# Planning stage: double-buffered run totals and bases, with the conversions moved to the Scalar engine

A Trainium2 kernel in raw Bass, reviewed for correctness before it was run.

## The reference

~~~python
import numpy as np
import jax
import jax.numpy as jnp
def _softmax(x, axis=-1):
    return jax.nn.softmax(x, axis=axis)
def _gelu(x):
    return jax.nn.gelu(x, approximate=True)
def _silu(x):
    return jax.nn.silu(x)
def _sigmoid(x):
    return jax.nn.sigmoid(x)
def _layernorm(x, axis=-1, eps=1e-05):
    m = jnp.mean(x, axis=axis, keepdims=True)
    v = jnp.var(x, axis=axis, keepdims=True)
    return (x - m) / jnp.sqrt(v + eps)
def _scatter_add(tgt, idx, src, axis=0):
    return tgt.at[idx].add(src)
def _segment_sum(src, seg, n):
    return jax.ops.segment_sum(src, seg, n)
kernel_name = 'mk_gnn_resnorm_d1_gnn_r8_3e2c7a'
def setup_inputs(seed: int=0):
    np.random.seed(seed)
    _w = jnp.asarray
    def _rec_inputs():
        import jax
        import jax.numpy as jnp
        _gk = jax.random.key(seed)
        x = -0.000202 + 1 * jax.random.normal(jax.random.fold_in(_gk, 1), (12500, 128), jnp.float32)
        _s = jax.random.randint(jax.random.fold_in(_gk, 2), (200000,), 0, 12500, jnp.int32)
        _d = jax.random.randint(jax.random.fold_in(_gk, 3), (200000,), 0, 12500, jnp.int32)
        _loop = jnp.arange(12500, dtype=jnp.int32)
        src = jnp.concatenate([_s, _d, _loop])
        dst = jnp.concatenate([_d, _s, _loop])
        _o = jnp.argsort(dst, stable=True)
        src = src[_o]
        dst = dst[_o]
        return (x, src, dst)
    x, src, dst = _rec_inputs()
    def _L0_gnn_setup():
        import jax, jax.numpy as jnp
        import numpy as np
        N_NODES = 6250
        N_EDGES = 100000
        DIM = 128
        ATTN_DIM = 64
        key = jax.random.key(seed)
        ks = jax.random.split(key, 8)
        X = jax.random.normal(ks[0], (N_NODES, DIM), dtype=jnp.float32)
        edge_index = jax.random.randint(ks[1], (2, N_EDGES), 0, N_NODES, dtype=jnp.int64)
        s = 1.0 / np.sqrt(DIM)
        sa = 1.0 / np.sqrt(ATTN_DIM)
        Wq = jax.random.uniform(ks[2], (DIM, ATTN_DIM), jnp.float32, -s, s)
        Wk = jax.random.uniform(ks[3], (DIM, ATTN_DIM), jnp.float32, -s, s)
        Wphi = jax.random.uniform(ks[4], (ATTN_DIM,), jnp.float32, -sa, sa)
        Wy_w = jax.random.uniform(ks[5], (DIM, DIM), jnp.float32, -s, s)
        Wy_b = jax.random.uniform(ks[6], (DIM,), jnp.float32, -s, s)
        We = jax.random.uniform(ks[7], (ATTN_DIM, DIM), jnp.float32, -sa, sa)
        return {'X': X, 'edge_index': edge_index, 'Wq': Wq, 'Wk': Wk, 'Wphi': Wphi, 'Wy_w': Wy_w, 'Wy_b': Wy_b, 'We': We}
    _L0_gnn_all = _L0_gnn_setup()
    _L0_gnn_in = {k: v for k, v in _L0_gnn_all.items() if k in ('Wq', 'Wk', 'Wphi', 'Wy_w', 'Wy_b', 'We')}
    del _L0_gnn_all
    return {'x': x, 'src': src, 'dst': dst, 'L0_gnn_Wq': _L0_gnn_in['Wq'], 'L0_gnn_Wk': _L0_gnn_in['Wk'], 'L0_gnn_Wphi': _L0_gnn_in['Wphi'], 'L0_gnn_Wy_w': _L0_gnn_in['Wy_w'], 'L0_gnn_Wy_b': _L0_gnn_in['Wy_b'], 'L0_gnn_We': _L0_gnn_in['We']}
def reference(x, src, dst, L0_gnn_Wq, L0_gnn_Wk, L0_gnn_Wphi, L0_gnn_Wy_w, L0_gnn_Wy_b, L0_gnn_We):
    import jax
    import jax.numpy as jnp
    def _L0_gnn_ref(X, edge_index, Wq, Wk, Wphi, Wy_w, Wy_b, We):
        import jax, jax.numpy as jnp
        import numpy as np
        N_NODES = 6250
        N_EDGES = 100000
        DIM = 128
        ATTN_DIM = 64
        N = X.shape[0]
        src, dst = (edge_index[0], edge_index[1])
        q = (X @ Wq)[src]
        k = (X @ Wk)[dst]
        e = jnp.tanh(q + k)
        scores = e @ Wphi
        scores = scores - jnp.max(scores)
        exp_scores = jnp.exp(scores)
        denom = jax.ops.segment_sum(exp_scores, src, num_segments=N)
        alpha = exp_scores / (denom[src] + 1e-09)
        vy = (X @ Wy_w + Wy_b)[dst]
        ve = e @ We
        msg = alpha[:, None] * (vy + ve)
        out = jax.ops.segment_sum(msg, src, num_segments=N)
        return out
    edge_index = jnp.stack([src, dst])
    x = _layernorm(x + _L0_gnn_ref(x, edge_index, L0_gnn_Wq, L0_gnn_Wk, L0_gnn_Wphi, L0_gnn_Wy_w, L0_gnn_Wy_b, L0_gnn_We), axis=-1)
    return x
_drawn_inputs = setup_inputs
def setup_inputs(seed=0):
    import zlib
    import numpy as np
    out = dict(_drawn_inputs(seed))
    spreads = {}
    factors = {}
    for name, (base, spread) in spreads.items():
        noise = np.random.default_rng([zlib.crc32(name.encode()), seed]).standard_normal(out[name].shape)
        drawn = base * np.exp(spread * noise) if base else spread * noise
        out[name] = jnp.asarray(drawn.astype(out[name].dtype))
    for name, factor in factors.items():
        out[name] = (out[name] * factor).astype(out[name].dtype)
    return out
~~~

## The kernel before

This version passed the check below.

Parts that the change does not touch are left out, as marked.

~~~python
import concourse.bass as bass
from concourse import mybir
from contextlib import ExitStack
PARTS = 128
COLS = 64
UNIT = 4
PAIR = 2
UNITS_PER_PAIR = PAIR * PARTS // UNIT
UNITS_PER_ROW = COLS // UNIT
UNITS_PER_TILE = PARTS // UNIT
CHUNK = 16
PAIRS_PER_CHUNK = CHUNK // PAIR
LOOSE_BOUND = 30.0
FAR = 65536.0
SKIP = float(1 << 21)
class Counter:
    def __init__(self, sem):
        self.sem, self.value = sem, 0
    def add(self, by):
        self.value += by
        return (self, self.value)
class Queue:
# ... lines 23 to 40 left out
def gnn_program(nc, x, src, dst, Wq, Wk, Wphi, Wy_w, Wy_b, We, out):
    f32, i32, u32 = mybir.dt.float32, mybir.dt.int32, mybir.dt.uint32
    bf16, f16 = mybir.dt.bfloat16, mybir.dt.float16
    ALU, ACT, AX = mybir.AluOpType, mybir.ActivationFunctionType, mybir.AxisListType
    N, D = x.shape
    E = src.shape[0]
    A = Wq.shape[1]
    NB = -(-N // PARTS)
    LAST = N - (NB - 1) * PARTS
    NT = -(-E // PARTS)
    EW = E // PARTS
    EREST = E - EW * PARTS
    ROW = A + D
    SUMS = D + A + 1
    SLOT = ROW + A + 1
    TPG = min(NT, PARTS * COLS // PARTS, (PARTS * COLS - NB * (UNIT - 1)) // PARTS)
    NG = -(-NT // TPG)
# ... lines 58 to 60 left out
    NP = -(-max_pairs // PAIRS_PER_CHUNK) * PAIRS_PER_CHUNK
    NTS = NP * PAIR
    LU = NTS * UNITS_PER_TILE
    MAPC = 16
    assert NP <= PARTS * MAPC and N + 1 < 1 << 14 and NB * (UNIT - 1) < PARTS * COLS // 2
    NBL = 8
    NBH = -(-NB // NBL)
    assert TPG * NBL <= 512
    PB = 512 // NB
    GB = 4
    table = nc.dram_tensor("table", (N + 1, ROW), f32).ap()
    slist = nc.dram_tensor("sorted_list", (LU, UNIT), i32).ap()
    ctx = ExitStack()
    with ctx:
        def scope():
            return ExitStack()
        def sb(where, name, shape, dt):
            return where.enter_context(nc.sbuf_tensor(name, shape, dt))
        def sem(name):
            return Counter(ctx.enter_context(nc.semaphore(name)))
        bank = [ctx.enter_context(nc.psum_tensor(f"bank{i}", [PARTS, 512], f32)) for i in range(8)]
# ... lines 82 to 101 left out
        Q = {k: Queue() for k in ("sync", "gpsimd", "vector", "scalar", "tensor")}
        SP, PO, VE, AC, PE = (Q[k] for k in ("sync", "gpsimd", "vector", "scalar", "tensor"))
        po, ve, ac, pe = sem("pool_done"), sem("vector_done"), sem("scalar_done"), sem("tensor_done")
        fence_sems = {k: sem(f"fence_{k}") for k in Q}
        def V(build, *waits):
            return VE.put(build, [(ve, ve.value), *waits] if ve.value else waits, ve)
        def fence():
            for k, q in Q.items():
# ... lines 110 to 135 left out
        ZU = max(z for z in range(1, 65) if LU // PARTS % z == 0)
# ... lines 137 to 139 left out
        MANY = 1 << 20
        pads = None
        if EREST:
            VE.put(lambda e: e.memset(srcs[:, EW:NT], MANY), (), ve)
            pads = VE.put(lambda e: e.memset(dsts[:, EW:NT], 0), (), ve)
        for t_, a_ in ((srcs, src), (dsts, dst)):
            SP.put(lambda e, t_=t_, a_=a_: e.dma_start(t_[:, 0:EW], a_[0:EW * PARTS].rearrange("(p c) -> p c", p=PARTS)), (), el, 16)
# ... lines 147 to 153 left out
        tabx = sem("table_x_written")
        PO.put(lambda e: e.iota(row1[:, :], [[1, PARTS]], base=1, channel_multiplier=0,
                                allow_small_or_imprecise_dtypes=True), (), po)
        PO.put(lambda e: e.iota(part[:, :], [[0, 1]], base=1, channel_multiplier=1,
                                allow_small_or_imprecise_dtypes=True), (), po)
        iotas = PO.put(lambda e: e.iota(row1c[:, :, :], [[1, PARTS], [0, CHUNK]], base=1, channel_multiplier=0,
                                        allow_small_or_imprecise_dtypes=True), (), po)
        V(lambda e: e.tensor_scalar(identf[:, :], row1[:, :], part[:, :], None, ALU.is_equal), iotas)
        V(lambda e: e.tensor_scalar(identb[:, :], row1[:, :], part[:, :], None, ALU.is_equal))
        V(lambda e: e.tensor_scalar(before[:, :], row1[:, :], part[:, :], None, ALU.is_gt))
        V(lambda e: e.scalar_tensor_tensor(before_far[:, :], identf[:, :], FAR, before[:, :], ALU.mult, ALU.add))
        V(lambda e: e.memset(ones[:, :], 1.0))
        V(lambda e: e.memset(onesf[:, :], 1.0))
        V(lambda e: e.tensor_reduce(BOUND, phi[:, :], AX.X, ALU.add, apply_absolute_value=True), loaded)
        V(lambda e: e.tensor_scalar(NSHIFT, BOUND, -1.0, None, ALU.mult))
        V(lambda e: e.tensor_scalar(passes[:, :], BOUND[0:1, :], LOOSE_BOUND, 1.0, ALU.is_ge, ALU.add))
        consts = (ve, ve.value)
        V(lambda e: e.memset(row0[:, :], 0.0))
        V(lambda e: e.tensor_scalar(row0[:, 0:A], phi[0:1, :], 0.0, 60.0, ALU.is_lt, ALU.mult))
        row0_made = V(lambda e: e.tensor_scalar(row0[:, 0:A], row0[:, 0:A], -30.0, None, ALU.add))
        tab0 = sem("table_row_0_written")
        SP.put(lambda e: e.dma_start(table[0:1, :], row0[:, :]), (row0_made,), tab0, 16)
# ... lines 176 to 179 left out
        def zero_list():
            AC.put(lambda e: e.dma_start(slist.rearrange("(p r a) u -> p r (a u)", p=PARTS, a=ZU), spread(zeros[:, :], LU // PARTS // ZU, ZU * UNIT)),
                   (zeroed,), lz, 16)
        TX = 4
        def table_x(i):
            r0, r1 = N * i // TX, N * (i + 1) // TX
            if r1 > r0:
                AC.put(lambda e: e.dma_start(table[1 + r0:1 + r1, A:ROW], x[r0:r1, :]), (), tabx, 16)
        PO.put(lambda e: e.iota(rowt[:, :, :], [[1, max(NBH, NBL)], [0, TPG]], base=0, channel_multiplier=0,
                                allow_small_or_imprecise_dtypes=True), (), po)
        rows = PO.put(lambda e: e.iota(rowbc[:, :, :], [[1, NB], [0, CHUNK]], base=0, channel_multiplier=0,
                                       allow_small_or_imprecise_dtypes=True), (), po)
        S_ = srcs[:, :]
        D_ = dsts[:, :]
        tmp = sortd[:, :, :].rearrange("p g e -> p (g e)")[:, 0:NT]
        a = V(lambda e: e.tensor_scalar(tmp, S_, 7, None, ALU.logical_shift_right), (el, el.value))
        blk_made = AC.put(lambda e: e.activation(blk[:, :], tmp, ACT.Copy), (a,), ac)
        high = rec_lo[:, :].bitcast(i32)
        a = VE.put(lambda e: e.tensor_scalar(high, tmp, NBL.bit_length() - 1, None, ALU.logical_shift_right), (a,), ve)
        hi_made = AC.put(lambda e: e.activation(blk_hi[:, :], high, ACT.Copy), (a,), ac)
        V(lambda e: e.tensor_scalar(tmp, tmp, NBL - 1, None, ALU.bitwise_and), blk_made)
        lo_made = V(lambda e: e.tensor_copy(blk_lo[:, :], tmp))
        parts_made = (hi_made, lo_made)
        V(lambda e: e.tensor_scalar(S_, S_, PARTS - 1, None, ALU.bitwise_and))
        a = AC.put(lambda e: e.activation(D_, D_, ACT.Copy, scale=256.0, bias=257.0), some((el, el.value), pads), ac)
        V(lambda e: e.tensor_tensor(D_, D_, S_, ALU.add), a)
        a = V(lambda e: e.tensor_scalar(tmp, D_, 11, None, ALU.logical_shift_right))
        AC.put(lambda e: e.activation(rec_hi[:, :], tmp, ACT.Copy), (a,), ac)
        a = V(lambda e: e.tensor_scalar(D_, D_, 2047, None, ALU.bitwise_and))
        AC.put(lambda e: e.activation(rec_lo[:, :], D_, ACT.Copy), (a, hi_made), ac)
        V(lambda e: e.memset(starts[:, :, 0:1], 0.0))
        COUNT, TURNED = [bank[4], bank[5]], [bank[6], bank[7]]
        c_ = {}
        short = V(lambda e: e.memset(counts[:, NG - 1, :], 0.0)) if g_tiles[-1] < TPG else None
        def count_onehots(g):
            k, T, a = g % 3, g_tiles[g], g * TPG
            for hot_, number, n in ((hoth, blk_hi, NBH), (hotl, blk_lo, NBL)):
                c_["hot", g] = VE.put(lambda e, h=hot_, b=number, n=n: e.tensor_tensor(
                    h[:, k, :, 0:T], spread(b[:, a:a + T], n, T), rowt[:, 0:n, 0:T], ALU.is_equal),
                    some(c_.get(("count", g - 3)), rows, *parts_made), ve)
        def count_tiles(g):
            k, T, C = g % 3, g_tiles[g], COUNT[g % 2]
            for t in range(T):
                c_["count", g] = PE.put(lambda e, t=t: e.matmul(C[0:NBH, t * NBL:(t + 1) * NBL], hoth[:, k, :, t], hotl[:, k, :, t], start=True, stop=True),
                                        some(c_["hot", g], c_.get(("tiles", g - 2))), pe)
            c_["tiles", g] = AC.put(lambda e: e.activation(tiles_of[:, g % 2, 0:T * NBL], C[0:NBH, 0:T * NBL], ACT.Copy),
                                    some(c_["count", g], c_.get(("turned", g - 2))), ac)
        def count_turn(g):
            T, C = g_tiles[g], TURNED[g % 2]
            tv = tiles_of[:, g % 2, 0:T * NBL].rearrange("h (t l) -> h l t", l=NBL)
            for l in range(NBL):
                c_["turned", g] = PE.put(lambda e, l=l: e.matmul(C[0:T, l * NBH:(l + 1) * NBH], tv[:, l, :], identb[0:NBH, 0:NBH], start=True, stop=True),
                                         some(c_["tiles", g], c_.get(("counts", g - 2)), consts), pe)
            c_["counts", g] = AC.put(lambda e: e.activation(counts[0:T, g, :].rearrange("t (h l) -> t h l", l=NBL),
                                                            C[0:T, 0:NBL * NBH].rearrange("t (l h) -> t h l", h=NBH), ACT.Copy),
                                     some(c_["turned", g], short), ac)
        xl = [sem(f"x_loaded_{i}") for i in range(2)]
        ks = [sem(f"k_stored_{i}") for i in range(2)]
        q3v = q3[:, :].rearrange("p (b s f) -> p b s f", s=3, f=A)
        NQ = -(-NB // GB)
        n_ = {}
        def q_split(i):
            b0 = i * GB
            n = min(GB, NB - b0)
            return i % 2, b0, n, n if b0 + n < NB or LAST == PARTS else n - 1
        def node_load(i):
            s, b0, n, whole = q_split(i)
            waits = some(n_.get(("turn", i - 2)))
            if whole < n:
                waits = [VE.put(lambda e: e.memset(xin[:, s, whole, :], 0.0), waits, ve)]
            if whole:
                n_["load", i] = SP.put(lambda e: e.dma_start(
# ... lines 252 to 255 left out
        def node_turn(i):
            s, b0, n, whole = q_split(i)
            X = bank[s]
            for j in range(n):
                n_["turn", i] = PE.put(lambda e, j=j: e.transpose(X[:, j * PARTS:(j + 1) * PARTS], xin[:, s, j, :], identf[:, :]),
                                       some(n_["load", i], n_.get(("xT", i - 2)), consts), pe)
            n_["xT", i] = AC.put(lambda e: e.activation(xT[:, s, 0:n * PARTS], X[:, 0:n * PARTS], ACT.Copy),
                                 some(n_["turn", i], n_.get(("kq", i - 2))), ac)
        def node_product(i):
            s, b0, n, whole = q_split(i)
            B_ = bank[2 + s]
            for j in range(n):
                n_["kq", i] = PE.put(lambda e, j=j: e.matmul(B_[:, j * 2 * A:(j + 1) * 2 * A], xT[:, s, j * PARTS:(j + 1) * PARTS],
                                                             wkq[:, :], start=True, stop=True),
                                     some(n_["xT", i], n_.get(("kq_out", i - 2)), loaded), pe)
            kq = B_[:, 0:n * 2 * A].rearrange("p (b c) -> p b c", c=2 * A)
            n_["kq_out", i] = AC.put(lambda e: e.activation(kst[:, s, 0:n, :], kq, ACT.Copy),
                                     some(n_["kq", i], n_.get(("k_stored", i - 2)), n_.get(("q", i - 2))), ac)
            for w0, w, r in [(0, whole, PARTS)] * (whole > 0) + [(whole, 1, LAST)] * (whole < n):
                r0 = 1 + (b0 + w0) * PARTS
                n_["k_stored", i] = AC.put(lambda e, w0=w0, w=w, r=r, r0=r0: e.dma_start(
                    table[r0:r0 + (w - 1) * PARTS + r, 0:A].rearrange("(b p) f -> p b f", p=r),
                    kst[0:r, s, w0:w0 + w, 0:A]), (n_["kq_out", i],), ks[s], 16)
        def node_q0(i):
            s, b0, n, whole = q_split(i)
            n_["q0", i] = AC.put(lambda e: e.activation(q3v[:, b0:b0 + n, 0, :], kst[:, s, 0:n, A:2 * A], ACT.Copy), (n_["kq_out", i],), ac)
        def node_q1(i):
            s, b0, n, whole = q_split(i)
            n_["q", i] = VE.put(lambda e: e.tensor_tensor(rest[:, s, 0:n, :], kst[:, s, 0:n, A:2 * A], q3v[:, b0:b0 + n, 0, :], ALU.subtract),
                                some(n_["q0", i], n_.get(("q2", i - 2))), ve)
            n_["q1", i] = AC.put(lambda e: e.activation(q3v[:, b0:b0 + n, 1, :], rest[:, s, 0:n, :], ACT.Copy), (n_["q", i],), ac)
        def node_q2(i):
            s, b0, n, whole = q_split(i)
            n_["q2", i] = VE.put(lambda e: e.tensor_tensor(q3v[:, b0:b0 + n, 2, :], rest[:, s, 0:n, :], q3v[:, b0:b0 + n, 1, :], ALU.subtract),
                                 (n_["q1", i],), ve)
        N_STAGES = [(node_load, 0), (node_turn, 1), (node_product, 2), (node_q0, 2), (node_q1, 3), (node_q2, 4)]
        GPS = -(-NG // (NQ + 4))
        C_STAGES = [(count_onehots, 0), (count_turn, 2), (count_tiles, 1)]
        STEPS = max(-(-(NG + 2) // GPS), NQ + 4)
        for i in range(STEPS):
            for stage, lag in N_STAGES:
                if 0 <= i - lag < NQ:
                    stage(i - lag)
            for g in range(i * GPS, (i + 1) * GPS):
                for stage, lag in C_STAGES:
                    if 0 <= g - lag < NG:
                        stage(g - lag)
            if 1 <= i <= TX:
                table_x(i - 1)
            if i == 0:
                zero_list()
        for i in range(STEPS, TX + 1):
            table_x(i - 1)
        SP.put(None, [(c, c.value) for c in (*xl, *ks)])
        AC.put(None, [(lz, 16)])
        fence()
        early.close()
        NE = NB + 1
        UPG = PARTS * UNITS_PER_ROW
        plan = scope()
        basei = sb(plan, "base_int", [PARTS, 3, PB, NB], i32)
        toti = basei[:, 0, :, :]
        unit_row = sb(plan, "unit_number_row", [PARTS, UPG], f16)
        unit_no = sb(plan, "unit_number", [PARTS, UNITS_PER_ROW], f32)
        ge = sb(plan, "unit_at_or_past_start", [PARTS, 2, UPG], f16)
        map_ge = sb(plan, "pair_past_block", [PARTS, MAPC, NB], bf16)
        stepi = sb(plan, "steps_int", [PARTS, 3, NG], i32)
        steph = sb(plan, "step_parts", [PARTS, NG, 2], f16)
        destf = sb(plan, "unit_destinations_f32", [PARTS, NG * UNITS_PER_ROW], f32)
        pair_no = sb(plan, "pair_number", [PARTS, MAPC], f32)
        bmf = sb(plan, "pair_block", [PARTS, MAPC], f32)
        minus = sb(plan, "minus_the_one_before", [PARTS, PARTS], f32)
        rowp = sb(plan, "row_block_pairs", [PARTS, 3, NB], f32)
        colf = sb(plan, "col_starts_units", [PARTS, 6, NG], f32)
        colp = sb(plan, "col_block_pairs", [PARTS, 4], f32)
        colpi = sb(plan, "col_block_pairs_int", [PARTS, 1], i32)
        colph = sb(plan, "col_block_pairs_f16", [PARTS, 1], f16)
        PO.put(lambda e: e.iota(unit_row[:, :], [[1, UPG]], base=0, channel_multiplier=0,
                                allow_small_or_imprecise_dtypes=True), (), po)
        PO.put(lambda e: e.iota(unit_no[:, :], [[1, UNITS_PER_ROW]], base=0, channel_multiplier=UNITS_PER_ROW,
                                allow_small_or_imprecise_dtypes=True), (), po)
        UNIT_BITS, UPP_BITS = UNIT.bit_length() - 1, UNITS_PER_PAIR.bit_length() - 1
        nos = PO.put(lambda e: e.iota(pair_no[:, :], [[1, MAPC]], base=0, channel_multiplier=MAPC,
                                      allow_small_or_imprecise_dtypes=True), (), po)
        assert UNIT == 1 << UNIT_BITS and UNITS_PER_PAIR == 1 << UPP_BITS
        TOT, BASE = bank[6], bank[7]
        tot_free = base_free = counted = (ac, ac.value)
        for g0 in range(0, NG, PB):
            m = min(PB, NG - g0)
            flat_c = counts[0:TPG, g0:g0 + m, 0:NB]
            v3 = lambda ap, m=m: ap[:, 0:m * NB].rearrange("p (g b) -> p g b", b=NB)
            a = PE.put(lambda e, f=flat_c, m=m: e.matmul(TOT[:, 0:m * NB], ones[0:TPG, :], f, start=True, stop=True), some(counted, tot_free), pe)
            b = PE.put(lambda e, f=flat_c, m=m: e.matmul(BASE[0:TPG, 0:m * NB], before[0:TPG, 0:TPG], f, start=True, stop=True), some(base_free), pe)
            tot_free = V(lambda e, m=m, v3=v3: e.tensor_scalar(toti[:, 0:m, :], v3(TOT[:, :]), float(UNIT - 1), None, ALU.add), a)
            V(lambda e, m=m: e.tensor_scalar(toti[:, 0:m, :], toti[:, 0:m, :], UNIT_BITS, None, ALU.logical_shift_right))
            V(lambda e, m=m, g0=g0: e.tensor_copy(units[:, g0:g0 + m, :], toti[:, 0:m, :]))
            unit_made = ve.value
            for g in range(g0, g0 + m):
                VE.put(lambda e, g=g: e.tensor_tensor_scan(starts[:, g, 1:NE], units[:, g, :], units[:, g, :], 0.0, ALU.add, ALU.bypass),
                       [(ve, unit_made)], ve)
            base_free = V(lambda e, m=m, g0=g0, v3=v3: e.scalar_tensor_tensor(
                basei[0:TPG, 0, 0:m, :], starts[0:TPG, g0:g0 + m, 0:NB], float(UNIT), v3(BASE[0:TPG, :]), ALU.mult, ALU.add), b)
            V(lambda e, m=m: e.tensor_scalar(basei[0:TPG, 1, 0:m, :], basei[0:TPG, 0, 0:m, :], -PARTS, None, ALU.bitwise_and))
            V(lambda e, m=m: e.tensor_scalar(basei[0:TPG, 2, 0:m, :], basei[0:TPG, 0, 0:m, :], PARTS - 1, None, ALU.bitwise_and))
            V(lambda e, m=m, g0=g0: e.tensor_copy(base[0:TPG, :, g0:g0 + m, :], basei[0:TPG, 1:3, 0:m, :]))
        COLB = bank[4]
        for g in range(NG):
            PE.put(lambda e, g=g: e.matmul(COLB[0:NE, g:g + 1], starts[0:1, g, :], ones[0:1, 0:1], start=True, stop=True), [(ve, ve.value)], pe)
            a = PE.put(lambda e, g=g: e.matmul(COLB[0:NB, NG + g:NG + g + 1], units[0:1, g, :], ones[0:1, 0:1], start=True, stop=True), (), pe)
        cstart, cunit, cupto, cdelta, cstep = (colf[:, i, :] for i in range(5))
        V(lambda e: e.tensor_copy(cstart[0:NE], COLB[0:NE, 0:NG]), a)
        V(lambda e: e.tensor_copy(cunit[0:NB], COLB[0:NB, NG:2 * NG]))
        V(lambda e: e.tensor_tensor_scan(cupto[0:NB], cunit[0:NB], cunit[0:NB], 0.0, ALU.add, ALU.bypass))
        V(lambda e: e.tensor_scalar(colpi[0:NB, :], cupto[0:NB, NG - 1:NG], float(UNITS_PER_PAIR - 1), None, ALU.add))
        V(lambda e: e.tensor_scalar(colpi[0:NB, :], colpi[0:NB, :], UPP_BITS, None, ALU.logical_shift_right))
        a = V(lambda e: e.tensor_copy(colph[0:NB, :], colpi[0:NB, :]))
        a = PE.put(lambda e: e.matmul(BASE[0:NB, 0:1], before[0:NB, 0:NB], colph[0:NB, :], start=True, stop=True), (a, base_free), pe)
        V(lambda e: e.tensor_scalar(colp[0:NB, 0:1], BASE[0:NB, 0:1], float(UNITS_PER_PAIR), None, ALU.mult), a)
        V(lambda e: e.tensor_tensor(cdelta[0:NB], cupto[0:NB], cunit[0:NB], ALU.subtract))
        V(lambda e: e.tensor_tensor(cdelta[0:NB], cdelta[0:NB], cstart[0:NB], ALU.subtract))
        V(lambda e: e.tensor_scalar(cdelta[0:NB], cdelta[0:NB], colp[0:NB, 0:1], None, ALU.add))
        V(lambda e: e.tensor_scalar(minus[:, :], row1[:, :], -1.0, part[:, :], ALU.add, ALU.is_equal))
        a = V(lambda e: e.tensor_tensor(minus[:, :], identf[:, :], minus[:, :], ALU.subtract))
        a = PE.put(lambda e: e.matmul(TOT[0:NE, 0:NG], minus[0:NB, 0:NE], cdelta[0:NB], start=True, stop=True), (a, tot_free), pe)
        V(lambda e: e.tensor_scalar(colp[:, 1:2], part[:, :], float(NE), SKIP, ALU.is_equal, ALU.mult))
        V(lambda e: e.tensor_scalar(cstep[0:NE], TOT[0:NE, 0:NG], colp[0:NE, 1:2], None, ALU.add), a)
        V(lambda e: e.tensor_copy(stepi[0:NE, 0, :], cstep[0:NE]))
        V(lambda e: e.tensor_scalar(stepi[0:NE, 1, :], stepi[0:NE, 0, :], 2047, None, ALU.bitwise_and))
        V(lambda e: e.tensor_scalar(stepi[0:NE, 2, :], stepi[0:NE, 0, :], 11, None, ALU.arith_shift_right))
        V(lambda e: e.tensor_copy(steph[0:NE, :, :].rearrange("p g s -> p s g"), stepi[0:NE, 1:3, :]))
        step_made = ve.value
        GH = 512 // (2 * UNITS_PER_ROW)
        DEST = bank[0:4]
        assert NG <= 4 * GH and UPG <= 2048
        ge_free = [None] * 2
        for g in range(NG):
            k = g % 2
            a = VE.put(lambda e, g=g, k=k: e.tensor_scalar(ge[0:NE, k, :], unit_row[0:NE, :], cstart[0:NE, g:g + 1], None, ALU.is_ge),
                       some(ge_free[k], nos, (ve, step_made)), ve)
            gv = ge[0:NE, k, :].rearrange("b (p j) -> b p j", j=UNITS_PER_ROW)
            for j in range(UNITS_PER_ROW):
                o = 2 * (g % GH * UNITS_PER_ROW + j)
                ge_free[k] = PE.put(lambda e, g=g, j=j, o=o, gv=gv: e.matmul(
                    DEST[g // GH][:, o:o + 2], gv[:, :, j], steph[0:NE, g, :], start=True, stop=True), (a,), pe)
        for h in range(-(-NG // GH)):
            m = min(GH, NG - h * GH)
            dv = DEST[h][:, 0:m * UNITS_PER_ROW * 2].rearrange("p (g j s) -> p g j s", g=m, s=2)
            df = destf[:, h * GH * UNITS_PER_ROW:(h * GH + m) * UNITS_PER_ROW].rearrange("p (g j) -> p g j", g=m)
            di = dest[:, h * GH * UNITS_PER_ROW:(h * GH + m) * UNITS_PER_ROW].rearrange("p (g j) -> p g j", g=m)
            V(lambda e, dv=dv, df=df, m=m: e.scalar_tensor_tensor(df, dv[:, :, :, 1], 2048.0, spread(unit_no[:, :], m, UNITS_PER_ROW), ALU.mult, ALU.add),
              *some(*ge_free))
            V(lambda e, dv=dv, df=df, di=di: e.tensor_tensor(di, df, dv[:, :, :, 0], ALU.add))
        tot, pairs, pend = (rowp[:, i, :] for i in range(3))
        toti2 = toti[:, 0, :]
        V(lambda e: e.tensor_reduce(tot, units[:, :, :].rearrange("p g b -> p b g"), AX.X, ALU.add))
        V(lambda e: e.tensor_scalar(toti2, tot, float(UNITS_PER_PAIR - 1), None, ALU.add))
        V(lambda e: e.tensor_scalar(toti2, toti2, UPP_BITS, None, ALU.logical_shift_right))
        V(lambda e: e.tensor_copy(pairs, toti2))
        V(lambda e: e.tensor_tensor_scan(pend, pairs, pairs, 0.0, ALU.add, ALU.bypass))
        V(lambda e: e.tensor_copy(used[:, :], pend[0:1, NB - 1:NB]))
        V(lambda e: e.tensor_tensor(map_ge[:, :, :], pair_no[:, :].rearrange("p (j a) -> p j a", a=1).to_broadcast([PARTS, MAPC, NB]),
                                    spread(pend, MAPC, NB), ALU.is_ge), nos)
        V(lambda e: e.tensor_reduce(bmf[:, :], map_ge[:, :, :], AX.X, ALU.add))
        V(lambda e: e.tensor_scalar(bmf[:, :], bmf[:, :], float(NB - 1), None, ALU.min))
        V(lambda e: e.tensor_scalar(bmap[:, 0, :], bmf[:, :], float(3 * A), None, ALU.mult))
        V(lambda e: e.tensor_scalar(bmap[:, 1, :], bmf[:, :], float(SUMS), None, ALU.mult))
        fence()
        plan.close()
        late = scope()
        NHC = -(-TPG // CHUNK)
        hot = sb(late, "block_onehots", [PARTS, 2, NHC, NB, CHUNK], bf16)
        hotr = sb(late, "row_onehots", [PARTS, 2, PARTS, CHUNK], bf16)
        hotc = sb(late, "col_onehots", [PARTS, 2, COLS, CHUNK], bf16)
        recc = sb(late, "col_records", [PARTS, 2, 2, COLS, CHUNK], f16)
        pos = sb(late, "places", [PARTS, 2, TPG], f32)
        posi = sb(late, "places_int", [PARTS, TPG], i32)
        prc = sb(late, "place_row_col_int", [PARTS, 2, TPG], i32)
        prow = sb(late, "place_row", [PARTS, 2, TPG], bf16)
        pcol = sb(late, "place_col", [PARTS, 2, TPG], bf16)
        shi = sb(late, "record_high_out", [PARTS, COLS], f32)
        relu = sb(late, "relu_out", [PARTS, 4, NB], bf16)
        near = sb(late, "one_minus_far", [PARTS, 1], f32)
        bias_of = sb(late, "place_bias", [PARTS, TPG], f32)
        def scalar_has(g, c, t0):
            return t0 == c * CHUNK and c < NHC - 1
        V(lambda e: e.memset(bias_of[:, :], -FAR))
        for c in range(NHC - 1):
            V(lambda e, t0=c * CHUNK: e.memset(bias_of[:, t0:t0 + min(PB, CHUNK)], -1.0))
        near_made = V(lambda e: e.memset(near[:, :], 1.0 - FAR))
        relu_n, relu_done, summed = [0], [None] * 4, {}
        hot_made, hot_free = {}, {}
        def make_hot(g, c):
            m = min(CHUNK, g_tiles[g] - c * CHUNK)
            a = g * TPG + c * CHUNK
            hot_made[g, c] = VE.put(lambda e: e.tensor_tensor(
                hot[:, g % 2, c, :, 0:m], spread(blk[:, a:a + m], NB, m), rowbc[:, :, 0:m], ALU.is_equal),
                some(hot_free.get((g - 2, c))), ve)
        PL = {VE: [bank[0], bank[1], bank[2], bank[7]], AC: [bank[3], bank[4]]}
        pl_free = {VE: [None] * 4, AC: [None] * 2}
        pl_n = {VE: 0, AC: 0}
        split_done, prow_free = {}, {}
        def place(g, c):
            T = min(g_tiles[g], (c + 1) * CHUNK)
            for t0 in range(c * CHUNK, T, PB):
                m = min(PB, T - t0)
                E_ = AC if scalar_has(g, c, t0) else VE
                k = pl_n[E_] % len(PL[E_])
                pl_n[E_] += 1
                P = PL[E_][k]
                for t in range(t0, t0 + m):
                    o = P[:, (t - t0) * NB:(t - t0 + 1) * NB]
                    sel = identb[0:TPG, t:t + 1].to_broadcast([TPG, PARTS])
                    PE.put(lambda e, o=o, sel=sel: e.matmul(o, sel, base[0:TPG, 0, g, :], start=True, stop=False),
                           some(pl_free[E_][k]), pe)
                    PE.put(lambda e, o=o, sel=sel: e.matmul(o, sel, base[0:TPG, 1, g, :], start=False, stop=False), (), pe)
                    placed = PE.put(lambda e, o=o, t=t: e.matmul(o, before_far[:, :], hot[:, g % 2, c, :, t - c * CHUNK], start=False, stop=True),
                                    (hot_made[g, c],), pe)
                if E_ is AC:
                    for t in range(t0, t0 + m):
                        w = relu_n[0] % len(relu_done)
                        relu_n[0] += 1
                        pl_free[AC][k] = relu_done[w] = AC.put(lambda e, P=P, t=t, t0=t0, w=w: e.activation(
                            relu[:, w, :], P[:, (t - t0) * NB:(t - t0 + 1) * NB], ACT.Relu, bias=near[:, :], accum_out=pos[:, g % 2, t:t + 1]),
                            some(placed, split_done.get(g - 2), relu_done[w], near_made), ac)
                    summed[g] = pl_free[AC][k]
                    continue
                pl_free[VE][k] = VE.put(lambda e, P=P, t0=t0, m=m: e.tensor_reduce(
                    pos[:, g % 2, t0:t0 + m], P[:, 0:m * NB].rearrange("p (t b) -> p t b", b=NB), AX.X, ALU.max),
                    some(placed, split_done.get(g - 2)), ve)
            hot_free[g, c] = placed
        def split_places(g):
            T = g_tiles[g]
            V(lambda e: e.tensor_tensor(posi[:, 0:T], pos[:, g % 2, 0:T], bias_of[:, 0:T], ALU.add), *some(summed.get(g)))
            V(lambda e: e.tensor_scalar(prc[:, 0, 0:T], posi[:, 0:T], COLS.bit_length() - 1, None, ALU.arith_shift_right))
            V(lambda e: e.tensor_scalar(prc[:, 1, 0:T], posi[:, 0:T], COLS - 1, None, ALU.bitwise_and))
            V(lambda e: e.tensor_scalar(prow[:, g % 2, 0:T], prc[:, 0, 0:T], 1.0, None, ALU.add))
            split_done[g] = V(lambda e: e.tensor_scalar(pcol[:, g % 2, 0:T], prc[:, 1, 0:T], 1.0, None, ALU.add))
        OUTP = [bank[5], bank[6]]
        outp_free = [None] * 2
# ... lines 495 to 497 left out
        def make_records(g, c):
            m = min(CHUNK, g_tiles[g] - c * CHUNK)
            a = g * TPG + c * CHUNK
            cols = slice(c * CHUNK, c * CHUNK + m)
            k = n_chunk[0] % 2
            n_chunk[0] += 1
            b = VE.put(lambda e: e.tensor_tensor(hotc[:, k, :, 0:m], spread(pcol[:, g % 2, cols], COLS, m), row1c[:, 0:COLS, 0:m], ALU.is_equal),
                       some(rec_free[k], split_done[g]), ve)
            VE.put(lambda e: e.tensor_tensor(hotr[:, k, :, 0:m], spread(prow[:, g % 2, cols], PARTS, m), row1c[:, :, 0:m], ALU.is_equal), (), ve)
            hi = VE.put(lambda e: e.tensor_tensor(recc[:, k, 0, :, 0:m], hotc[:, k, :, 0:m], spread(rec_hi[:, a:a + m], COLS, m), ALU.mult), (b,), ve)
            for t in range(m):
                rec_made[g, c] = AC.put(lambda e, t=t: e.activation(recc[:, k, 1, :, t], hotc[:, k, :, t], ACT.Copy, scale=rec_lo[:, a + t:a + t + 1]),
                             some(b, rec_free[k]), ac)
            rec_made[g, c] = (rec_made[g, c], hi, k)
        def add_records(g, c):
            T = g_tiles[g]
            O = OUTP[g % 2]
            lo_, hi, k = rec_made[g, c]
            for t in range(min(CHUNK, T - c * CHUNK)):
                last = PE.put(lambda e, t=t: e.matmul(O[:, 0:2 * COLS], hotr[:, k, :, t], recc[:, k, :, :, t],
                                                      start=c + t == 0, stop=c * CHUNK + t == T - 1), some(hi, lo_, outp_free[g % 2]), pe)
            rec_free[k] = last
            if c == -(-T // CHUNK) - 1:
                gather_hi[g] = AC.put(lambda e: e.activation(shi[:, :], O[:, 0:COLS], ACT.Copy, scale=2048.0),
                                      some(last, outp_free[(g - 1) % 2]), ac)
        def merge_and_move(g):
            O = OUTP[g % 2]
            done = outp_free[g % 2] = VE.put(lambda e: e.tensor_tensor(sortd[:, g, :], shi[:, :], O[:, COLS:2 * COLS], ALU.add), (gather_hi[g],), ve)
            for j in range(UNITS_PER_ROW):
                o = g * UNITS_PER_ROW + j
                PO.put(lambda e, j=j, o=o: e.indirect_dma_start(
                    slist, bass.IndirectOffsetOnAxis(ap=dest[:, o:o + 1].bitcast(u32), axis=0),
                    sortd[:, g, j * UNIT:(j + 1) * UNIT], None, bounds_check=LU - 1, oob_is_err=False), (done,), move, 16)
        owed = []
        def pay():
# ... lines 533 to 563 left out
        lists = scope()
        gidx = sb(lists, "dst_rows", [PARTS, NTS], i32)
        lo = sb(lists, "src_in_block", [PARTS, NTS], bf16)
        lof = sb(lists, "src_in_block_f32", [PARTS, NTS], f32)
        score = sb(lists, "scores", [PARTS, NTS], f32)
        RING = 6
# ... lines 570 to 575 left out
        rows_sb = sums[:, 0:-(-NTS // PARTS) * PARTS]
        vi = score[:, :].bitcast(i32)
        NR = -(-NTS // PARTS)
        rw, rrest = NTS // PARTS, NTS % PARTS
        ll = sem("list_loaded")
        flat = slist.rearrange("(t a) u -> t (a u)", a=UNITS_PER_TILE)
        if rrest:
            z = VE.put(lambda e: e.memset(rows_sb[:, rw * PARTS:NR * PARTS], 0.0), (), ve)
            SP.put(lambda e: e.dma_start(rows_sb[0:rrest, rw * PARTS:NR * PARTS].bitcast(i32), flat[rw * PARTS:NTS, :]), (z,), ll, 16)
        if rw:
            SP.put(lambda e: e.dma_start(rows_sb[:, 0:rw * PARTS].rearrange("p (k e) -> p k e", e=PARTS).bitcast(i32),
                                         flat[0:rw * PARTS, :].rearrange("(k p) e -> p k e", p=PARTS)), (), ll, 16)
        V(lambda e: e.tensor_copy(rows_sb, rows_sb.bitcast(i32)), (ll, ll.value))
        LB = [bank[6], bank[7]]
# ... lines 590 to 611 left out
        QK, OT, SM = [bank[0], bank[1]], [bank[2], bank[3]], [bank[4], bank[5]]
# ... lines 613 to 637 left out
        def turn(p):
            c, k = p // PAIRS_PER_CHUNK, p // PAIRS_PER_CHUNK % 2
            O = OT[p % 2][:, 0:PARTS].bitcast(bf16)
# ... lines 641 to 690 left out
        NC = NP // PAIRS_PER_CHUNK
        FIRST_ASKED = min(NC, -(-sure_pairs // PAIRS_PER_CHUNK) + 1)
# ... lines 693 to 700 left out
        STAGES = [(gather, 0), (turn, 1), (qk, 2), (scores, 3), (total, 5), (scores2, 3), (accumulate, 6), (weigh, 4)]
# ... lines 702 to 730 left out
        FB = 2
        FX, FR = 4, 3
# ... lines 733 to 746 left out
        TT, NUM = [bank[0], bank[1]], [bank[2], bank[3]]
        TE = A + 1
# ... lines 749 to 815 left out
        NF = -(-NB // FB)
        F_STAGES = [(f_load, 0), (f_turn, 2), (f_product, 3), (f_invert, 5), (f_stats, 4), (f_residual, 3), (f_norm, 5), (f_aggregate, 4)]
# ... lines 818 to 889 left out
_INS = ["x", "src", "dst", "L0_gnn_Wq", "L0_gnn_Wk", "L0_gnn_Wphi", "L0_gnn_Wy_w", "L0_gnn_Wy_b", "L0_gnn_We"]
def kernel(**inputs):
# ... lines 892 to 896 left out
    for name in _INS:
        a = np.ascontiguousarray(inputs[name])
        arrays[f"in_{name}"] = a
        args.append(nc.dram_tensor(f"in_{name}", a.shape, mybir.dt.from_np(a.dtype), kind="ExternalInput").ap())
    shape = arrays["in_x"].shape
    args.append(nc.dram_tensor("out", shape, mybir.dt.float32, kind="ExternalOutput").ap())
# ... lines 903 to 906 left out
~~~

## The change

The loop that turns per-tile block counts into unit counts, block starts and place bases ran almost wholly on the Vector engine, one trip at a time. The change gives each trip one of two slots in `toti` and `basei` and one of two PSUM banks for each matmul. The PSUM evacuation and the copies into `units` and `base` move to the Scalar engine. The scans read the integer totals directly, so the Vector engine need not wait for `units`.

~~~diff
--- before.py
+++ after.py
@@ -312,10 +312,10 @@
         early.close()
         NE = NB + 1
         UPG = PARTS * UNITS_PER_ROW
         plan = scope()
-        basei = sb(plan, "base_int", [PARTS, 3, PB, NB], i32)
-        toti = basei[:, 0, :, :]
+        basei = sb(plan, "base_int", [PARTS, 2, 3, PB, NB], i32)
+        toti = sb(plan, "run_totals", [PARTS, 2, PB, NB], i32)
         unit_row = sb(plan, "unit_number_row", [PARTS, UPG], f16)
         unit_no = sb(plan, "unit_number", [PARTS, UNITS_PER_ROW], f32)
         ge = sb(plan, "unit_at_or_past_start", [PARTS, 2, UPG], f16)
         map_ge = sb(plan, "pair_past_block", [PARTS, MAPC, NB], bf16)
@@ -337,28 +337,35 @@
         UNIT_BITS, UPP_BITS = UNIT.bit_length() - 1, UNITS_PER_PAIR.bit_length() - 1
         nos = PO.put(lambda e: e.iota(pair_no[:, :], [[1, MAPC]], base=0, channel_multiplier=MAPC,
                                       allow_small_or_imprecise_dtypes=True), (), po)
         assert UNIT == 1 << UNIT_BITS and UNITS_PER_PAIR == 1 << UPP_BITS
+        TOTS, BASES = [bank[6], bank[0]], [bank[7], bank[1]]
+        b_ = {}
+        counted = (ac, ac.value)
+        for n, g0 in enumerate(range(0, NG, PB)):
+            k, m = n % 2, min(PB, NG - g0)
+            flat_c = counts[0:TPG, g0:g0 + m, 0:NB]
+            T_, B_ = TOTS[k], BASES[k]
+            v3 = lambda ap, m=m: ap[:, 0:m * NB].rearrange("p (g b) -> p g b", b=NB)
+            a = PE.put(lambda e, f=flat_c, m=m, T_=T_: e.matmul(T_[:, 0:m * NB], ones[0:TPG, :], f, start=True, stop=True), some(counted, b_.get(("tot", n - 2))), pe)
+            b = PE.put(lambda e, f=flat_c, m=m, B_=B_: e.matmul(B_[0:TPG, 0:m * NB], before[0:TPG, 0:TPG], f, start=True, stop=True), some(b_.get(("base", n - 2))), pe)
+            a = b_["tot", n] = AC.put(lambda e, m=m, v3=v3, k=k, T_=T_: e.activation(toti[:, k, 0:m, :], v3(T_[:, :]), ACT.Copy, bias=float(UNIT - 1)),
+                                      some(a, b_.get(("starts", n - 2)), b_.get(("units", n - 2))), ac)
+            a = VE.put(lambda e, m=m, k=k: e.tensor_scalar(toti[:, k, 0:m, :], toti[:, k, 0:m, :], UNIT_BITS, None, ALU.logical_shift_right), (a,), ve)
+            b_["units", n] = AC.put(lambda e, m=m, g0=g0, k=k: e.activation(units[:, g0:g0 + m, :], toti[:, k, 0:m, :], ACT.Copy), (a,), ac)
+            for g in range(g0, g0 + m):
+                b_["starts", n] = VE.put(lambda e, g=g, g0=g0, k=k: e.tensor_tensor_scan(
+                    starts[:, g, 1:NE], toti[:, k, g - g0, :], toti[:, k, g - g0, :], 0.0, ALU.add, ALU.bypass), (a,), ve)
+            b_["base", n] = V(lambda e, m=m, g0=g0, v3=v3, k=k, B_=B_: e.scalar_tensor_tensor(
+                basei[0:TPG, k, 0, 0:m, :], starts[0:TPG, g0:g0 + m, 0:NB], float(UNIT), v3(B_[0:TPG, :]), ALU.mult, ALU.add),
+                *some(b, b_.get(("parts", n - 2))))
+            a = b_["base", n]
+            for part_, mask in ((1, -PARTS), (2, PARTS - 1)):
+                a2 = VE.put(lambda e, m=m, k=k, part_=part_, mask=mask: e.tensor_scalar(
+                    basei[0:TPG, k, part_, 0:m, :], basei[0:TPG, k, 0, 0:m, :], mask, None, ALU.bitwise_and), (a,), ve)
+            b_["parts", n] = AC.put(lambda e, m=m, g0=g0, k=k: e.activation(base[0:TPG, :, g0:g0 + m, :], basei[0:TPG, k, 1:3, 0:m, :], ACT.Copy), (a2,), ac)
         TOT, BASE = bank[6], bank[7]
-        tot_free = base_free = counted = (ac, ac.value)
-        for g0 in range(0, NG, PB):
-            m = min(PB, NG - g0)
-            flat_c = counts[0:TPG, g0:g0 + m, 0:NB]
-            v3 = lambda ap, m=m: ap[:, 0:m * NB].rearrange("p (g b) -> p g b", b=NB)
-            a = PE.put(lambda e, f=flat_c, m=m: e.matmul(TOT[:, 0:m * NB], ones[0:TPG, :], f, start=True, stop=True), some(counted, tot_free), pe)
-            b = PE.put(lambda e, f=flat_c, m=m: e.matmul(BASE[0:TPG, 0:m * NB], before[0:TPG, 0:TPG], f, start=True, stop=True), some(base_free), pe)
-            tot_free = V(lambda e, m=m, v3=v3: e.tensor_scalar(toti[:, 0:m, :], v3(TOT[:, :]), float(UNIT - 1), None, ALU.add), a)
-            V(lambda e, m=m: e.tensor_scalar(toti[:, 0:m, :], toti[:, 0:m, :], UNIT_BITS, None, ALU.logical_shift_right))
-            V(lambda e, m=m, g0=g0: e.tensor_copy(units[:, g0:g0 + m, :], toti[:, 0:m, :]))
-            unit_made = ve.value
-            for g in range(g0, g0 + m):
-                VE.put(lambda e, g=g: e.tensor_tensor_scan(starts[:, g, 1:NE], units[:, g, :], units[:, g, :], 0.0, ALU.add, ALU.bypass),
-                       [(ve, unit_made)], ve)
-            base_free = V(lambda e, m=m, g0=g0, v3=v3: e.scalar_tensor_tensor(
-                basei[0:TPG, 0, 0:m, :], starts[0:TPG, g0:g0 + m, 0:NB], float(UNIT), v3(BASE[0:TPG, :]), ALU.mult, ALU.add), b)
-            V(lambda e, m=m: e.tensor_scalar(basei[0:TPG, 1, 0:m, :], basei[0:TPG, 0, 0:m, :], -PARTS, None, ALU.bitwise_and))
-            V(lambda e, m=m: e.tensor_scalar(basei[0:TPG, 2, 0:m, :], basei[0:TPG, 0, 0:m, :], PARTS - 1, None, ALU.bitwise_and))
-            V(lambda e, m=m, g0=g0: e.tensor_copy(base[0:TPG, :, g0:g0 + m, :], basei[0:TPG, 1:3, 0:m, :]))
+        tot_free = base_free = b_["parts", n]
         COLB = bank[4]
         for g in range(NG):
             PE.put(lambda e, g=g: e.matmul(COLB[0:NE, g:g + 1], starts[0:1, g, :], ones[0:1, 0:1], start=True, stop=True), [(ve, ve.value)], pe)
             a = PE.put(lambda e, g=g: e.matmul(COLB[0:NB, NG + g:NG + g + 1], units[0:1, g, :], ones[0:1, 0:1], start=True, stop=True), (), pe)
@@ -405,9 +412,9 @@
             V(lambda e, dv=dv, df=df, m=m: e.scalar_tensor_tensor(df, dv[:, :, :, 1], 2048.0, spread(unit_no[:, :], m, UNITS_PER_ROW), ALU.mult, ALU.add),
               *some(*ge_free))
             V(lambda e, dv=dv, df=df, di=di: e.tensor_tensor(di, df, dv[:, :, :, 0], ALU.add))
         tot, pairs, pend = (rowp[:, i, :] for i in range(3))
-        toti2 = toti[:, 0, :]
+        toti2 = toti[:, 0, 0, :]
         V(lambda e: e.tensor_reduce(tot, units[:, :, :].rearrange("p g b -> p b g"), AX.X, ALU.add))
         V(lambda e: e.tensor_scalar(toti2, tot, float(UNITS_PER_PAIR - 1), None, ALU.add))
         V(lambda e: e.tensor_scalar(toti2, toti2, UPP_BITS, None, ALU.logical_shift_right))
         V(lambda e: e.tensor_copy(pairs, toti2))
~~~

## The check

The check is the build for the chip, then a run in the instruction-level simulator with its race detector on. The run must end, and the outputs must be finite and agree with the reference within bounds. The ways it can end:

A. it passes
B. a data race: two accesses to the same memory (SBUF, PSUM or DRAM) that nothing orders, a PSUM bank conflict among them
C. a semaphore race: a wait that different increments can meet, or an increment or clear that is not ordered with a wait and can change what the wait sees
D. deadlock or hang: instructions wait on each other for ever, whether the build finds the cycle, the simulator stops, or the run times out
E. NaN or inf turns up in an output or on the way
F. wrong values: finite, but they differ from the reference by more than the check allows
G. a read of memory that was never written or still holds another tile's data, or an access out of bounds
H. the build refuses the kernel: no space, an operand or instruction that the hardware rules do not allow, or a check of the builder such as low-precision accumulation
I. the chip stops the program with an error

## The review, before the run

Sizes: N=12500 gives NB=98, and E=412500 gives NT=3223. TPG is 61, NG is 53 and PB is 5. The loop therefore makes 11 trips, n=0..10; the last has g0=50, m=3 and k=0.

**PSUM inside the loop.** Each `T_` matmul waits on `("tot", n - 2)`, the Scalar read of the same bank. Each `B_` matmul waits on `("base", n - 2)`, the Vector read. One output is at most 5*98=490 fp32 columns, which fits one bank. Safe.

**PSUM after the loop.** Banks 0 and 1 become `DEST`. Those matmuls wait on a `ge` operation that follows `step_made`. That is later on Vector than every shift (each behind its Scalar read) and every base operation. `TOT` and `BASE` are reused behind `b_["parts", 10]` and Vector waits. Safe.

**`toti`.** The Scalar write of trip n waits on `("starts", n - 2)` and `("units", n - 2)`, so both readers of the slot are finished. The shift waits on the Scalar write. The scans and the `units` copy wait on the shift. Safe.

**`basei` and `base`.** The base operation goes through `V`, so it follows all earlier Vector work, and it also waits on `("parts", n - 2)`. Both masks wait on it. The Scalar copy waits on the second mask, and the counter covers the first. `base` is read only after the fence. Safe.

**Deadlock.** Scalar order is tot, units, parts per trip. Vector order is shift, scans, base, masks. Each wait points to the same trip earlier in the chain or to trip n-2, so no cycle arises.

**Space and build.** `basei` takes 11760 bytes and `toti` 3920 per partition, 9800 more than before. The plan scope comes to about 38 KiB, against about 48 KiB for the `late` scope allocated after it closes. Copy with an immediate bias onto int32 already appears on `D_`. The scan's int32 input is new, but VectorE converts integers to fp32 and the values are small. Captured loop variables are bound as lambda defaults.

**Numerics.** Totals plus 3, the shift and the masks are the same small integers as before.

**`units`: least trust.** Its writer moved from Vector to Scalar: `b_["units", n] = AC.put(...)`. The first reader after the loop is the unchanged COLB loop. There the `starts` matmul waits on `[(ve, ve.value)]`. The matmul on `units[0:1, g, :]` has the empty wait `()` and relies on the preceding one. That was enough while a Vector copy wrote `units`.

What the Vector wait now implies about Scalar:
- Vector's newest Scalar waits are the shift of trip 10, on `("tot", 10)`, and base 10, on `("parts", 8)`.
- In Scalar order, tot 10 follows units 9 and parts 9, so `units` for g=0..49 is covered.
- Units 10 comes after tot 10. It waits for shift 10, and nothing on Vector in that trip waits for it: the scans read `toti`, and base and masks never touch `units`.

So the Scalar write of `units[:, 50:53, :]` and the PE reads at g=50, 51 and 52 have no ordering path. `counted` predates the loop. `base_free`, which is parts 10 and would cover units 10, is first awaited by the later `before`/`colph` matmul into `BASE`, after all COLB matmuls.

The later `tensor_reduce` over `units` is safe, because Vector has by then waited on that `BASE` matmul. The write to `toti2` is safe for the same reason.

In time the Scalar copy would probably finish first: three scans, one base operation, two masks and a hundred matmuls precede the first exposed read. Values would then be right, but a detector that follows semaphore order should report a read-after-write race between PE and Scalar on `units`.

Chances: A 8%, B 83%, C 1%, D 1%, E 1%, F 1%, G 1%, H 4%, I 0%.

Forecast: B.

## The result

The version failed with a data race.

~~~text
RaceCondition: Single-core race (core 0)
READ(run_units) without proper synchronization with prior op WRITE(run_units) which is Activation instruction #274, but this READ is only synchronized with Activation instructions through #273.
Prior Instruction I-48104 : ACT Activation wait:S[vector_done]>=272 out=[dt.float16@run_units_set+4900:[[5194, 128], [1, 294]]] in=[dt.int32@run_totals_set:[[980, 128], [1, 294]], 0, 1, 0] func=ActivationFunctionType.Copy  update:S[scalar_done]++1
Current Instruction I-68641 :  PE Matmult out=[dt.float32@bank4_set+103:[[512, 98], [1, 1]]] in=[dt.bfloat16@ones_set:[[128, 1], [1, 1]], dt.float16@run_units_set+4900:[[5194, 1], [1, 98]]] start_tensor_calc=True stop_tensor_calc=True tile_size=(32, 128) tile_position=(0, 0)  update:S[tensor_done]++1
~~~

## The repair

A later version passed the same check. Against the failing version:

~~~diff
--- before.py
+++ after.py
@@ -361,19 +361,19 @@
             a = b_["base", n]
             for part_, mask in ((1, -PARTS), (2, PARTS - 1)):
                 a2 = VE.put(lambda e, m=m, k=k, part_=part_, mask=mask: e.tensor_scalar(
                     basei[0:TPG, k, part_, 0:m, :], basei[0:TPG, k, 0, 0:m, :], mask, None, ALU.bitwise_and), (a,), ve)
             b_["parts", n] = AC.put(lambda e, m=m, g0=g0, k=k: e.activation(base[0:TPG, :, g0:g0 + m, :], basei[0:TPG, k, 1:3, 0:m, :], ACT.Copy), (a2,), ac)
         TOT, BASE = bank[6], bank[7]
         tot_free = base_free = b_["parts", n]
         COLB = bank[4]
         for g in range(NG):
-            PE.put(lambda e, g=g: e.matmul(COLB[0:NE, g:g + 1], starts[0:1, g, :], ones[0:1, 0:1], start=True, stop=True), [(ve, ve.value)], pe)
+            PE.put(lambda e, g=g: e.matmul(COLB[0:NE, g:g + 1], starts[0:1, g, :], ones[0:1, 0:1], start=True, stop=True), [(ve, ve.value), base_free], pe)
             a = PE.put(lambda e, g=g: e.matmul(COLB[0:NB, NG + g:NG + g + 1], units[0:1, g, :], ones[0:1, 0:1], start=True, stop=True), (), pe)
         cstart, cunit, cupto, cdelta, cstep = (colf[:, i, :] for i in range(5))
         V(lambda e: e.tensor_copy(cstart[0:NE], COLB[0:NE, 0:NG]), a)
         V(lambda e: e.tensor_copy(cunit[0:NB], COLB[0:NB, NG:2 * NG]))
         V(lambda e: e.tensor_tensor_scan(cupto[0:NB], cunit[0:NB], cunit[0:NB], 0.0, ALU.add, ALU.bypass))
         V(lambda e: e.tensor_scalar(colpi[0:NB, :], cupto[0:NB, NG - 1:NG], float(UNITS_PER_PAIR - 1), None, ALU.add))
         V(lambda e: e.tensor_scalar(colpi[0:NB, :], colpi[0:NB, :], UPP_BITS, None, ALU.logical_shift_right))
         a = V(lambda e: e.tensor_copy(colph[0:NB, :], colpi[0:NB, :]))
         a = PE.put(lambda e: e.matmul(BASE[0:NB, 0:1], before[0:NB, 0:NB], colph[0:NB, :], start=True, stop=True), (a, base_free), pe)
~~~

## Why

**The fault.** The failing version moved the writer of `units` from the Vector engine to the Scalar engine:

`b_["units", n] = AC.put(lambda e, m=m, g0=g0, k=k: e.activation(units[:, g0:g0 + m, :], toti[:, k, 0:m, :], ACT.Copy), (a,), ac)`

The first reader after the loop was left as it was. In the COLB loop, the matmul on `starts[0:1, g, :]` waits on `[(ve, ve.value)]`. The matmul on `units[0:1, g, :]` has the wait `()` and inherits what the one before it waited for. When a Vector `tensor_copy` wrote `units`, that single Vector value covered both operands. Now it covers all of `starts` but not all of `units`.

**Which trip.** `units` holds 53 groups of 98 numbers, which is the 5194 in the message. The write at offset 4900 is group 50 (50 × 98), and its length 294 is 3 × 98. That is the last trip: g0=50, m=3, n=10. The read also starts at 4900, and its output is column 103 of bank 4, which is `NG + g` = 53 + 50. The reader is therefore the `units` matmul at g=50.

**Why 273 and not 274.** In trip 10 the Scalar queue holds the evacuation into `toti`, then the copy into `units`, then the copy into `base`. The Vector shift waits for the evacuation. The scans, the base operation and the masks follow on Vector, and none of them waits for the `units` copy, since the scans read `toti`. The tensor engine waits for Vector's count after the masks, so through Vector it knows of Scalar work only as far as trip 10's evacuation. The `units` copy is the very next Scalar entry, which agrees with #274 against #273.

Groups 0 to 49 are covered, because their copies stand earlier in the Scalar queue than that evacuation. This is why the report names group 50 and not group 0.

**The repair.** One line changes: the `starts` matmul now waits on `[(ve, ve.value), base_free]`. After the loop `base_free` is `b_["parts", n]` with n=10, the Scalar entry directly after the `units` copy. Reaching that count means the `units` copy has completed. The `units` matmul follows on the same queue and inherits the wait. This is a true read-after-write ordering, not a way round the check, and the repaired version passed.

The wait is written for every `g`, though the first would do for the later ones too. The existing `(a, base_free)` on the later matmul into `BASE` remains, and its `base_free` is now already met. The double-buffering waits inside the trip loop are unchanged and play no part in the fault.

**Not settled.** A wait on `b_["units", n]` in place of `base_free`, beside `(ve, ve.value)`, should also suffice and would release the tensor engine one Scalar copy sooner; not run. The report names group 50 only. By the same reasoning groups 51 and 52 were exposed as well, but no message shows it.

## On a chip

It could do harm on a chip: by the code nothing holds the matmul back until that copy is done, so a late Scalar copy would leave old bytes in groups 50 to 52 for it to read, and `cunit`, the pair counts made from it and the list destinations could be wrong without an error. By the code's order, Vector work and about a hundred matmuls come before the exposed read, so the copy would probably finish first, but no timing is shown. The Trainium skill's "Trainium Architecture — The Big Picture" says the engines run in parallel and that unsynchronised access to the same memory is a real hazard.

## The review in hindsight

The review named the fault and the letter. The deciding step was to ask what the unchanged wait `[(ve, ve.value)]` still implies about Scalar once Scalar writes `units`, and to answer it in queue order: "`units` for g=0..49 is covered", while "Units 10 comes after tot 10" and "nothing on Vector in that trip waits for it". The message agrees to the group: offset 4900, Scalar known through #273, the write #274. It also noted that `base_free` would cover the copy but is awaited only after all COLB matmuls; the repair adds the same wait to the COLB loop.

## What to carry to other kernels

When a write moves to another engine, visit every reader of that buffer, including those in lines that do not change, and ask whether their waits, directly or through another engine, reach the new writer's entry for each write. An empty wait that leans on the previous instruction may have been sized for the old writer. In a loop with one-trip or two-trip slack, check the last trip by itself: earlier trips may be covered by later entries of the same queue, while the last write may have nothing behind it that the reader waits for.
